# A change to a kernel

A Trainium2 kernel in raw Bass. Each change is traced through the code before it is run; then its result is given, and at the end why.

## The inputs

From the reference program:

~~~python
kernel_name = 'mk_prb_d1_jaxref_r8_28bbe6'
~~~

The reference program's inputs, by name, type and shape:

~~~text
L0_attn_x: float32 [4, 512, 256]
L0_attn_wq: float32 [256, 256]
L0_attn_wk: float32 [256, 256]
L0_attn_wv: float32 [256, 256]
L0_attn_wo: float32 [256, 256]
L0_ffn_gate_w: float32 [64, 256]
L0_ffn_w_gate: float32 [64, 256, 176]
L0_ffn_w_up: float32 [64, 256, 176]
L0_ffn_w_down: float32 [64, 176, 256]
L0_ffn_sw_gate: float32 [256, 352]
L0_ffn_sw_up: float32 [256, 352]
L0_ffn_sw_down: float32 [352, 256]
~~~

## The kernel

This version passes the check below. Parts that the changes do not touch are left out, as marked.

~~~python
from contextlib import ExitStack
import concourse.bass as bass
from concourse import mybir
ALU = mybir.AluOpType
ACT = mybir.ActivationFunctionType
AX = mybir.AxisListType
F32 = mybir.dt.float32
BF16 = mybir.dt.bfloat16
U32 = mybir.dt.uint32
P = 128
B, S, D = 4, 512, 256
T = B * S
NC = T // P
CB = S // P
H, DK = 16, 16
HB = P // DK
E, TOPK, CAP, I = 64, 6, 32, 176
IH = I // 2
IS = 2 * I
EG = P // CAP
NG = E // EG
NU = B * 2
NA = 2 * NU
NT = 6
KQ = NT * DK
KM = KQ + 3
EPS = 1e-5
BIG = 3.0e38
SM = [(0, 128), (128, 128), (256, 96)]
NDV = 2 + 3 * EG
C_ID, C_COS, C_SIN, C_BASE, C_OWN, C_PERM, C_TRI, C_M1, C_M2, C_IDS, C_END = (
    0, 128, 640, 1152, 1216, 1220, 1348, 1476, 1604, 1732, 1764)
def score_fills():
    first = [(qc, h, n) for qc, n in ((0, 4), (1, 2), (2, 1), (3, 1)) for h in range(0, 4, n)]
    second = [(kc, h, n) for kc, n in ((0, 1), (1, 1), (2, 2), (3, 4)) for h in range(0, 4, n)]
    return first, second
FIRST, SECOND = score_fills()
NF = len(FIRST)
PT_OFF = [0, 4 * 512, 4 * (512 + 384), 4 * (512 + 384 + 256)]
PT_W = 4 * (512 + 384 + 256 + 128)
MAX_Q = ((0, 1, 2), (3, 4, 5), (6, 7, 8), (9, 10))
EXP_Q = ((), (0, 1, 2), (3, 4, 5, 6), (7, 8, 9, 10))
def schedule():
    out = [("wT", i) for i in range(5)]
    for c in range(NC):
        out.append(("xT", c))
        if c == CB:
            out.append(("proj", 0))
        if c == 2 * CB:
            out.append(("proj", 1))
        if c >= 1:
            out.append(("lg", c - 1))
    out += [("lg", NC - 1), ("route", 0)]
    out += [("att", (0, q)) for q in range(4)] + [("pos", 0), ("pos", 1), ("weights", 0)]
    out += [("oh", 0), ("oh", 1), ("mT", 0)]
    out += [("att", (1, q)) for q in range(4)]
    out += [("oh", 2), ("mT", 1), ("oh", 3), ("disp", 0), ("wperm", 0), ("slots", 0), ("proj", 2), ("V", 0)]
    for s in range(2, NA + 3):
        experts = []
        for g in (2 * (s - 2), 2 * (s - 2) + 1):
            experts.append([("xg", g), ("gu", g), ("aT", g), ("dn", g)] if g < NG else [])
        fill = []
        if s % 2 == 0 and 4 <= s and s // 2 + 1 < NU:
            fill.append(("proj", s // 2 + 1))
        if s % 4 == 1 and s < NA:
            fill.append(("V", s // 4))
        if 3 <= s < NA + 2 and s % 4 != 2:
            fill.append(("sh", ((s - 3) // 4, (s - 3) % 4)))
        if s >= 6 and s % 4 == 2:
            fill += [("fin", s - 6 + i) for i in range(CB)]
        if s < NA + 2:
            for q in range(4):
                out.append(("att", (s, q)))
                out += experts[0][q:q + 1]
        if s >= 3 and s % 2 == 1 and s < NA + 2:
            out.append(("norm", (s - 3) // 2))
        if s < NA:
            out += fill[:1] + [("mT", s)]
            fill = fill[1:]
        while experts[1] or fill:
            out += experts[1][:1] + fill[:1]
            experts[1], fill = experts[1][1:], fill[1:]
        if 11 <= s < 19:
            out += [("comb", 2 * (s - 11)), ("comb", 2 * (s - 11) + 1)]
        if 13 <= s < 18:
            out += [("store", 2 * (s - 13)), ("store", 2 * (s - 13) + 1)]
    out += [("store", c) for c in range(10, NC)]
    return out
SCHED = schedule()
RING = {"wT": (1, "act"), "xT": (1, "act"), "lg": (1, "act"), "pos": (1, "dve"), "wperm": (1, "act"),
        "proj": (4, "dve"), "V": (2, "act"), "mT": (1, "act"), "xg": (1, "act"), "gu": (1, "dve"),
        "aT": (1, "act"), "dn": (1, "act"), "sh": (2, "dve"), "fin": (1, "dve")}
EARLY_BANKS = 5
def ring_counts():
    fill, emptied, banks, before, count, last = {}, [], [], [], {"act": 0, "dve": 0}, {}
    early = True
    for stage in SCHED:
        early = early and stage[0] != "att"
        if stage[0] in RING:
            fill[stage] = len(emptied)
            k, engine = RING[stage[0]]
            for _ in range(k):
                n = len(emptied)
                count[engine] += 1
                emptied.append((engine, count[engine]))
                banks.append(n % (EARLY_BANKS if early else 2))
                before.append(last.get(banks[n]))
                last[banks[n]] = n
    return fill, emptied, banks, before
FILL, EMPTIED, BANKS, BEFORE = ring_counts()
LAST_EARLY = FILL[("pos", 0)] - 1
def program(nc, x, wq, wk, wv, wo, gate_w, w_gate, w_up, w_down, sw_gate, sw_up, sw_down, const, out):
    xn_rows = nc.dram_tensor("xn_rows", (T, D), F32, kind="Internal").ap()
    y_rows = nc.dram_tensor("y_rows", (1 + E * CAP, D), F32, kind="Internal").ap()
    parts_d = nc.dram_tensor("parts_d", (2, 2, 3, DK, HB, S), BF16, kind="Internal").ap()
    with ExitStack() as ctx:
        def sb(name, shape, dt=F32):
            return ctx.enter_context(nc.sbuf_tensor(name, shape, dt))
        def bank(name):
            return ctx.enter_context(nc.psum_tensor(name, [P, 512], F32))
        def sem(name):
            return ctx.enter_context(nc.semaphore(name))
        cst = sb("cst", [P, C_END])
        cstb = sb("cstb", [P, C_END - C_TRI], BF16)
# ... lines 125 to 134 left out
        acc = sb("acc", [P, NC, D])
# ... lines 136 to 141 left out
        newton = sb("newton", [P, B, CB])
        def carver(region):
            at = [0]
            def carve(n, dt=F32):
                lo = at[0]
                at[0] += n if dt == F32 else n // 2
                return region[:, lo:at[0]] if dt == F32 else region[:, lo:at[0]].bitcast(dt)
            return carve
        probs = sb("probs", [P, PT_W])
        att_mem = sb("att_mem", [P, CB * H * 32 + 2 * S + 3 * S])
        carve = carver(att_mem)
        vhat = carve(CB * H * 32).rearrange("p (c h w) -> p c h w", c=CB, h=H)
        aT = carve(2 * S).rearrange("p (k t) -> p k t", k=2)
        hT = carve(3 * S).rearrange("p (m t) -> p m t", m=3)
        carve = carver(att_mem)
        valid = carve(NC * E).rearrange("p (c e) -> p c e", c=NC)
        key = carve(NC * E).rearrange("p (c e) -> p c e", c=NC)
        pos1 = carve(NC * E, BF16).rearrange("p (c e) -> p c e", c=NC)
        disp = carve(NC * NG * NDV, BF16).rearrange("p (c g n) -> p c g n", c=NC, g=NG)
        carve = carver(att_mem)
        xn = carve(NC * D).rearrange("p (c d) -> p c d", c=NC)
        wgu_mem = sb("wgu_mem", [P, 2 * 2 * EG * 2 * I])
        carve = carver(wgu_mem)
        L = carve(NC * (E + 2)).rearrange("p (c e) -> p c e", c=NC)
        Lrep = carve(NC * (E + 2)).rearrange("p (c e) -> p c e", c=NC)
        mask = carve(NC * E, BF16).rearrange("p (c e) -> p c e", c=NC)
        cum = carve(NC * E, BF16).rearrange("p (c e) -> p c e", c=NC)
        ex = carve(NC * E).rearrange("p (c e) -> p c e", c=NC)
        carve = carver(wgu_mem)
        wraw = carve(8 * D).rearrange("p (w o d) -> p w o d", w=4, o=2)
        top8 = sb("top8", [P, NC, 8])
        negtop = sb("negtop", [P, NC])
        exsum = sb("exsum", [P, NC])
        rsum = sb("rsum", [P, NC])
        slot8 = sb("slot8", [P, NC, 8])
        slotu = sb("slotu", [P, NC, 8], U32)
        got = sb("got", [P, NG, NDV])
        tokf = sb("tokf", [P, NG])
        toku = sb("toku", [P, NG], U32)
        w3 = sb("w3", [P, NG, EG])
        wgot = sb("wgot", [P, NG])
        wslot = sb("wslot", [P, NG])
        xg = sb("xg", [P, 4, D])
        xgT = sb("xgT", [P, 2, 2, P])
        wgu = wgu_mem[:, :].rearrange("p (a g e k i) -> p a g e k i", a=2, g=2, e=EG, k=2)
        wdn = sb("wdn", [P, 2, EG, 2, D])
        onehot = wdn[:, :, :, :, :].rearrange("p a e k d -> p (a e k d)").bitcast(BF16).rearrange(
            "p (n k e) -> p n k e", k=CAP, e=EG)
        th = sb("th", [P, I])
        ga = sb("ga", [P, I])
        hx = sb("hx", [P, I])
        hxT = sb("hxT", [IH, 2, P])
        ys = sb("ys", [P, 2, D])
        zrow = sb("zrow", [1, D])
        tsh = sb("tsh", [P, S])
        gsh = sb("gsh", [P, S])
        rots = sb("rots", [P, 2, 2, S])
        rot1, rot2 = rots[:, 0, :, :], rots[:, 1, :, :]
        parts = sb("parts", [P, 2, 3, S], BF16)
# ... lines 201 to 209 left out
        ysum = wdn_flat[:, 2 * TOPK * D:(2 * TOPK + 1) * D]
        pmax = [bank(f"pmax{i}") for i in range(2)]
        psc = [bank(f"psc{i}") for i in range(2)]
        pO = bank("pO")
        pD = bank("pD")
        ring = [bank(f"ring{i}") for i in range(2)] + psc + [pO]
        c_in = sem("c_in"); w_in = sem("w_in"); sw_in = sem("sw_in")
        x_in = [sem(f"x_in{b}") for b in range(B)]
        xn_out = sem("xn_out")
        const_b = sem("const_b"); pool_set = sem("pool_set"); rotw = sem("rotw")
        var_ready = sem("var_ready"); std_ready = sem("std_ready")
        xn_ready = sem("xn_ready")
        ring_full = sem("ring_full"); act_emptied = sem("act_emptied"); dve_emptied = sem("dve_emptied")
        mask_ready = sem("mask_ready"); negtop_ready = sem("negtop_ready"); ex_ready = sem("ex_ready")
        cum_ready = sem("cum_ready"); onehot_ready = sem("onehot_ready"); onehot_used = sem("onehot_used")
        weights_ready = sem("weights_ready"); got_ready = sem("got_ready")
        slots_ready = sem("slots_ready"); tok_ready = sem("tok_ready")
        xg_in = [sem(f"xg_in{i}") for i in range(4)]
        wgu_in = [sem(f"wgu_in{i}") for i in range(2)]
        wdn_in = [sem(f"wdn_in{i}") for i in range(2)]
        tanh_ready = sem("tanh_ready"); hx_ready = sem("hx_ready")
        y_out = [sem(f"y_out{i}") for i in range(2)]
        z_out = sem("z_out")
        tsh_ready = sem("tsh_ready")
        rot_ready = sem("rot_ready"); parts_ready = sem("parts_ready")
        parts_out = sem("parts_out")
        qk_in = [sem(f"qk_in{i}") for i in range(2)]
        max_full = sem("max_full"); max_emptied = sem("max_emptied"); mp_ready = sem("mp_ready")
# ... lines 238 to 243 left out
        def emptied(eng, stage, k=None):
            n = FILL[stage] + (RING[stage[0]][0] - 1 if k is None else k)
            engine, count = EMPTIED[n]
            eng.wait_ge(act_emptied if engine == "act" else dve_emptied, count)
        def filled(eng, stage, k=0):
            n = FILL[stage] + k
            eng.wait_ge(ring_full, n + 1)
            return ring[BANKS[n]]
        order = {}
        for kind, arg in SCHED:
            order[(kind, arg)] = sum(1 for k2, _ in order if k2 == kind)
        ident = cst[:, C_ID:C_ID + P]
        tri = cstb[:, 0:P]
        mask_qk = cstb[:, P:2 * P]
        mask_kq = cstb[:, 2 * P:3 * P]
        ids = cstb[:, 3 * P:3 * P + 2 * NC].rearrange("p (c t) -> p c t", t=2)
        cosT = cst[:, C_COS:C_COS + S]
        sinT = cst[:, C_SIN:C_SIN + S]
        x_v = x.rearrange("b (c p) d -> b p c d", p=P)
        xn_v = xn_rows.rearrange("(b c p) d -> b p c d", p=P, c=CB)
        out_v = out.rearrange("b (c p) d -> b c p d", p=P)
        def acc_count(c, kind):
            n = 0
            for k2, a2 in SCHED:
                if k2 in ("fin", "comb"):
                    n += 1
                    if k2 == kind and a2 == c:
                        return n
        block = ctx.enter_context(nc.Block())
        @block.sync
        def _(sp):
            sp.dma_start(cst[:, :], const).then_inc(c_in, 16)
            for i, w in enumerate((wq, wk, wv, wo)):
                sp.dma_start(wraw[:, i, :, :], w.rearrange("(o p) d -> p o d", p=P)).then_inc(w_in, 16)
            sp.dma_start(graw[:, :], gate_w).then_inc(w_in, 16)
            for b in range(B):
                sp.dma_start(acc[:, CB * b:CB * b + CB, :], x_v[b]).then_inc(x_in[b], 16)
            sp.dma_start(swg[:, :, :], sw_gate.rearrange("(p k) i -> p k i", k=2)).then_inc(sw_in, 16)
            sp.dma_start(swu[:, :, :], sw_up.rearrange("(p k) i -> p k i", k=2)).then_inc(sw_in, 16)
            for m, (m0, mw) in enumerate(SM):
                sp.dma_start(swd[0:mw, m, :], sw_down[m0:m0 + mw, :]).then_inc(sw_in, 16)
            def load_experts(G):
                buf = G % 2
                if G >= 2:
                    emptied(sp, ("gu", G - 2))
                elif G == 0:
                    sp.wait_ge(weights_ready, 1)
                for i, w in enumerate((w_gate, w_up)):
                    sp.dma_start(wgu[:, buf, i, :, :, :].rearrange("p e k i -> p e (k i)"),
                                 w[EG * G:EG * G + EG].rearrange("e (p k) i -> p e (k i)", k=2)
                                 ).then_inc(wgu_in[buf], 16)
                if G >= 2:
                    emptied(sp, ("dn", G - 2))
                else:
                    sp.wait_ge(onehot_used, 4)
                sp.dma_start(wdn[0:IH, buf, :, :, :].rearrange("p e k d -> p e (k d)"),
                             w_down[EG * G:EG * G + EG].rearrange("e (p k) d -> p e (k d)", k=2)
                             ).then_inc(wdn_in[buf], 16)
            for kind, a in SCHED:
                if kind == "xT" and a % CB == 0:
                    b = a // CB
                    sp.wait_ge(xn_ready, CB * (b + 1))
                    sp.dma_start(xn_v[b], xn[:, CB * b:CB * b + CB, :]).then_inc(xn_out, 16)
                elif kind == "disp":
                    load_experts(0)
                    load_experts(1)
                    sp.wait_ge(pool_set, 1)
                    sp.dma_start(y_rows[0:1, :], zrow[:, :]).then_inc(z_out, 16)
                elif kind == "proj":
                    buf = a % 2
                    sp.wait_ge(parts_ready, a + 1)
                    if a >= 2:
                        sp.wait_ge(qk_in[buf], 9 * 16 * (a // 2))
                    for i in range(2):
                        for t in range(3):
                            sp.dma_start(parts_d[buf, i, t].rearrange("d h n -> h d n"),
                                         parts[:, i, t, :]).then_inc(parts_out, 16)
                    sp.wait_ge(parts_out, 6 * 16 * (a + 1))
                    if a >= 2:
                        sp.wait_ge(sc_full, NF * (2 * a - 2))
                    for t, src in enumerate((0, 0, 0, 1, 1, 2)):
                        sp.dma_start(q6[DK * t:DK * t + DK, buf, :, :], parts_d[buf, 0, src]
                                     ).then_inc(qk_in[buf], 16)
                    for t0, n in ((0, 3), (3, 2), (5, 1)):
                        sp.dma_start(k6[DK * t0:DK * (t0 + n), buf, :, :],
                                     parts_d[buf, 1, 0:n].rearrange("t d h n -> (t d) h n")
                                     ).then_inc(qk_in[buf], 16)
                elif kind == "dn":
                    emptied(sp, ("dn", a))
                    sp.dma_start(y_rows[1 + P * a:1 + P * a + P, :], ys[:, a % 2, :]).then_inc(y_out[a % 2], 16)
                    if a + 2 < NG:
                        load_experts(a + 2)
                elif kind == "store":
                    sp.wait_ge(acc_done, max(acc_count(a, "fin"), acc_count(a, "comb")))
                    sp.dma_start(out_v[a // CB, a % CB], acc[:, a, :]).then_inc(out_done, 16)
            sp.wait_ge(out_done, 16 * NC)
        @block.gpsimd
        def _(pool):
            links = [0]
            def link(ins):
                links[0] += 1
                ins.then_inc(pool_chain, 1)
                pool.wait_ge(pool_chain, links[0])
            nc.gpsimd.memset(zrow[:, :], 0.0).then_inc(pool_set, 1)
            nc.gpsimd.memset(onesb[:, :], 1.0).then_inc(pool_set, 1)
# ... lines 349 to 352 left out
            nc.gpsimd.memset(L[:, :, E:E + 2], BIG).then_inc(pool_set, 1)
            pool.wait_ge(pool_set, 5)
            nc.gpsimd.memset(k6[KQ:P, :, :, :], 1.0).then_inc(pool_set, 1)
            pool.wait_ge(pool_set, 6)
            nc.gpsimd.memset(cum[:, 0, :], 0.0).then_inc(pool_set, 1)
            def gather_tokens(G):
                if G >= 4:
                    emptied(pool, ("xg", G - 4))
                pool.indirect_dma_start(out=xg[:, G % 4, :], out_offset=None, in_=xn_rows,
                                        in_offset=bass.IndirectOffsetOnAxis(ap=toku[:, G:G + 1], axis=0)
                                        ).then_inc(xg_in[G % 4], 16)
            for kind, a in SCHED:
                if kind == "xT" and a == 1:
                    for i in range(2):
                        emptied(pool, ("wT", i))
                        for o in range(2):
                            nc.gpsimd.tensor_copy(wR[:, i, :, o::2], wT[:, i, :, 1 - o::2]).then_inc(rotw, 1)
                elif kind == "proj":
                    for i in range(2):
                        pool.wait_ge(rot_ready, 4 * a + 2 * i + 2)
                        if a >= 1 and i == 0:
                            pool.wait_ge(parts_out, 6 * 16 * a)
                        link(nc.gpsimd.tensor_add(rot1[:, i, :], rot1[:, i, :], rot2[:, i, :]))
                        link(nc.gpsimd.tensor_copy(parts[:, i, 0, :], rot1[:, i, :]))
# ... lines 377 to 380 left out
                                                       ALU.subtract)
                        if i == 0:
                            link(last)
                    last.then_inc(parts_ready, 1)
                elif kind == "disp":
                    pool.wait_ge(tok_ready, 1)
                    pool.wait_ge(xn_out, 16 * B)
                    for G in range(4):
                        gather_tokens(G)
                elif kind == "slots":
                    pool.wait_ge(onehot_used, 4)
                    pool.wait_ge(slots_ready, 1)
                    nc.gpsimd.memset(vhat[:, :, :, :], 0.0).then_inc(pool_set, 1)
                elif kind == "xg" and a + 4 < NG:
                    gather_tokens(a + 4)
                elif kind == "comb":
                    if a == 0:
                        pool.wait_ge(slots_ready, 1)
                        pool.wait_ge(z_out, 16)
                        for i in range(2):
                            pool.wait_ge(y_out[i], 16 * (NG // 2))
                    if a >= 2:
                        pool.wait_ge(gb_used, a - 1)
                    for k in range(TOPK):
                        pool.indirect_dma_start(out=gb[:, a % 2, k, :], out_offset=None, in_=y_rows,
                                                in_offset=bass.IndirectOffsetOnAxis(
                                                    ap=slotu[:, a, k:k + 1], axis=0)
                                                ).then_inc(gb_in[a % 2], 16)
        @block.scalar
        def _(act):
            act.wait_ge(c_in, 16)
            nc.scalar.activation(cstb[:, :], cst[:, C_TRI:C_END], ACT.Copy).then_inc(const_b, 1)
            nc.scalar.activation(identb[:, :], ident, ACT.Copy).then_inc(const_b, 1)
            tanhs = 0
            for kind, a in SCHED:
                if kind == "wT":
                    r = filled(act, (kind, a))
                    if a < 4:
                        nc.scalar.activation(wT[:, a, :, :].rearrange("p k d -> p (k d)"), r[:, :],
                                             ACT.Copy).then_inc(act_emptied, 1)
                    else:
                        nc.scalar.activation(gT[:, :, :].rearrange("p k e -> p (k e)"), r[:, 0:2 * E],
                                             ACT.Copy).then_inc(act_emptied, 1)
                elif kind == "xT":
                    if a == 0:
                        act.wait_ge(var_ready, B)
                        nc.scalar.activation(std[:, :, :], vareps[:, :, :], ACT.Sqrt).then_inc(std_ready, 1)
                    r = filled(act, (kind, a))
                    nc.scalar.activation(xnT[:, :, P * a:P * a + P],
                                         r[:, 0:2 * P].rearrange("p (k t) -> p k t", k=2),
                                         ACT.Copy).then_inc(act_emptied, 1)
                elif kind == "lg":
                    r = filled(act, (kind, a))
                    nc.scalar.activation(L[:, a, 0:E], r[:, 0:E], ACT.Copy).then_inc(act_emptied, 1)
                elif kind == "pos" and a == 0:
                    act.wait_ge(negtop_ready, 1)
                    emptied(act, ("lg", NC - 1))
                    for c in range(NC):
                        nc.scalar.activation(ex[:, c, :], L[:, c, 0:E], ACT.Exp, bias=negtop[:, c:c + 1],
                                             accum_out=exsum[:, c:c + 1]).then_inc(ex_ready, 1)
                elif kind == "V":
                    if a == 0:
                        act.wait_ge(pool_set, 8)
                    else:
                        act.wait_ge(pv_done, CB * 4 * a)
                    for i in range(2):
                        r = filled(act, (kind, a), i)[:, :].rearrange("p (c h2 e d) -> p c h2 e d", c=2, e=2, d=DK)
                        vv = vhat[:, 2 * i:2 * i + 2, :, :].rearrange("p c (h2 e) w -> p c h2 e w", e=2)
                        for cc in range(2):
                            for e in range(2):
                                last = nc.scalar.activation(vv[:, cc, :, e, DK * e:DK * e + DK],
                                                            r[:, cc, :, e, :], ACT.Copy)
                        last.then_inc(act_emptied, 1)
                elif kind == "mT":
                    if a >= 2:
                        act.wait_ge(m_in[a % 2], 48 * (a // 2))
                    r = filled(act, (kind, a))
                    nc.scalar.activation(mrow[:, a % 2, :], r[:, :].bitcast(BF16)[0:12, 0:S],
                                         ACT.Copy).then_inc(act_emptied, 1)
                    emptied(act, (kind, a))
                    for t in range(3):
# ... lines 462 to 474 left out
                elif kind == "xg":
# ... lines 476 to 478 left out
                    nc.scalar.activation(xgT[:, a % 2, :, :].rearrange("p k t -> p (k t)"), r[:, 0:2 * P],
                                         ACT.Copy).then_inc(act_emptied, 1)
                elif kind == "gu":
                    r = filled(act, (kind, a))
# ... lines 483 to 485 left out
                elif kind == "aT":
                    r = filled(act, (kind, a))
                    nc.scalar.activation(hxT[:, :, :].rearrange("p k t -> p (k t)"), r[0:IH, 0:2 * P],
                                         ACT.Copy).then_inc(act_emptied, 1)
                elif kind == "wperm":
                    r = filled(act, (kind, a))
                    nc.scalar.activation(wslot[:, :], r[:, 0:NG], ACT.Copy).then_inc(act_emptied, 1)
                elif kind == "dn":
                    r = filled(act, (kind, a))
# ... lines 495 to 509 left out
        def _(dve):
            links = [0]
            def link(ins):
                links[0] += 1
                ins.then_inc(dve_chain, 1)
                dve.wait_ge(dve_chain, links[0])
            def variances(b):
                dve.wait_ge(x_in[b], 16)
                for c in range(CB):
                    last = nc.vector.bn_stats(st6[:, b, c, :], acc[:, CB * b + c, :])
                link(last)
                for c in range(CB):
                    last = nc.vector.bn_aggr(mv[:, b, c, :], st6[:, b, c, :])
                link(last)
                nc.vector.tensor_scalar(vareps[:, b, :], mv[:, b, :, 1], EPS, None, ALU.add).then_inc(var_ready, 1)
            shs = 0
            for kind, a in SCHED:
                if kind == "xT" and a == 0:
# ... lines 528 to 535 left out
                    for c in range(NC):
                        nc.vector.tensor_scalar(xn[:, c, :], acc[:, c, :], mv[:, c // CB, c % CB, 0:1],
                                                rstd[:, c // CB, c % CB:c % CB + 1], ALU.subtract, ALU.mult
                                                ).then_inc(xn_ready, 1)
                elif kind == "route":
                    emptied(dve, ("lg", NC - 1))
                    dve.wait_ge(pool_set, 7)
                    for c in range(NC):
# ... lines 544 to 546 left out
                    for c in range(NC):
                        last = nc.vector.match_replace(Lrep[:, c, :], top8[:, c, :], L[:, c, :], -BIG)
                    link(last)
                    nc.vector.tensor_tensor(mask[:, :, :], L[:, :, 0:E], Lrep[:, :, 0:E], ALU.is_gt
                                            ).then_inc(mask_ready, 1)
                    dve.wait_ge(mask_ready, 1)
                    for c in range(1, NC):
                        nc.vector.tensor_tensor(cum[:, c, :], cum[:, c - 1, :], mask[:, c - 1, :], ALU.add
                                                ).then_inc(cum_ready, 1)
                        dve.wait_ge(cum_ready, c)
                elif kind == "pos":
                    if a == 0:
                        dve.wait_ge(xn_out, 16 * B)
                        emptied(dve, ("xT", NC - 1))
                    r = filled(dve, (kind, a))[:, :].rearrange("p (c e) -> p c e", e=E)
                    cs = slice(8 * a, 8 * a + 8)
                    base = cst[:, C_BASE:C_BASE + E].rearrange("p (o e) -> p o e", o=1).broadcast_to([P, 8, E])
                    link(nc.vector.scalar_tensor_tensor(valid[:, cs, :], r, float(CAP), mask[:, cs, :],
                                                        ALU.is_lt, ALU.mult))
                    nc.vector.tensor_tensor(key[:, cs, :], r, base, ALU.add)
                    nc.vector.scalar_tensor_tensor(pos1[:, cs, :], r, 1.0, valid[:, cs, :],
                                                   ALU.add, ALU.mult).then_inc(dve_emptied, 1)
                    emptied(dve, (kind, a))
                    link(nc.vector.tensor_tensor(key[:, cs, :], key[:, cs, :], valid[:, cs, :], ALU.mult))
                elif kind == "weights":
                    dve.wait_ge(ex_ready, NC)
                    link(nc.vector.reciprocal(rsum[:, :], exsum[:, :]))
                    rb = rsum[:, :].rearrange("p (c o) -> p c o", o=1).broadcast_to([P, NC, E])
                    link(nc.vector.tensor_tensor(ex[:, :, :], ex[:, :, :], rb, ALU.mult))
                    exg = ex[:, :, :].rearrange("p c (g e) -> p (c g) e", e=EG)
                    dg = disp[:, :, :, :].rearrange("p c g n -> p (c g) n")
                    part = [dg[:, :, 2 + EG * t:2 + EG * t + EG] for t in range(3)]
                    link(nc.vector.tensor_copy(part[0], exg))
                    link(nc.vector.tensor_tensor(exg, exg, part[0], ALU.subtract))
                    link(nc.vector.tensor_copy(part[1], exg))
                    link(nc.vector.tensor_tensor(part[2], exg, part[1], ALU.subtract))
                    idb = ids.rearrange("p c (o t) -> p c o t", o=1).broadcast_to([P, NC, NG, 2])
                    dve.wait_ge(const_b, 1)
                    nc.vector.tensor_copy(disp[:, :, :, 0:2], idb).then_inc(weights_ready, 1)
                elif kind == "oh":
                    if a >= 1:
                        dve.wait_ge(onehot_used, a)
                    src = pos1[:, 4 * a:4 * a + 4, :].rearrange("p c (g e) -> p (c g) e", e=EG)
                    for k in range(CAP):
                        last = nc.vector.tensor_scalar(onehot[:, :, k, :], src, float(k + 1), None, ALU.is_equal)
                    last.then_inc(onehot_ready, 1)
                elif kind == "disp":
                    dve.wait_ge(onehot_used, 4)
                    link(nc.vector.tensor_copy(got[:, :, :].rearrange("p g n -> p (g n)"), pD[:, 0:NG * NDV]))
                    link(nc.vector.scalar_tensor_tensor(tokf[:, :], got[:, :, 0], float(P), got[:, :, 1],
                                                        ALU.mult, ALU.add))
                    nc.vector.tensor_copy(toku[:, :], tokf[:, :]).then_inc(tok_ready, 1)
                    link(nc.vector.tensor_tensor(w3[:, :, :], got[:, :, 2:2 + EG], got[:, :, 2 + EG:2 + 2 * EG], ALU.add))
                    link(nc.vector.tensor_tensor(w3[:, :, :], w3[:, :, :], got[:, :, 2 + 2 * EG:NDV], ALU.add))
                    own = cst[:, C_OWN:C_OWN + EG].rearrange("p (o e) -> p o e", o=1).broadcast_to([P, NG, EG])
                    link(nc.vector.tensor_tensor(w3[:, :, :], w3[:, :, :], own, ALU.mult))
                    nc.vector.tensor_reduce(wgot[:, :], w3[:, :, :], AX.X, ALU.add).then_inc(tok_ready, 1)
                elif kind == "slots":
                    for c in range(NC):
                        last = nc.vector.max(slot8[:, c, :], key[:, c, :])
                    link(last)
                    nc.vector.tensor_copy(slotu[:, :, :], slot8[:, :, :]).then_inc(slots_ready, 1)
                elif kind == "proj":
                    if a == 0:
                        dve.wait_ge(c_in, 16)
                    for i in range(2):
                        if a >= 1 and i == 0:
# ... lines 614 to 688 left out
        def _(pe):
            def wait_emptied(n):
                engine, count = EMPTIED[n]
                pe.wait_ge(act_emptied if engine == "act" else dve_emptied, count)
            def claim(stage, k=0):
                n = FILL[stage] + k
                if BEFORE[n] is not None:
                    wait_emptied(BEFORE[n])
                return ring[BANKS[n]]
# ... lines 698 to 725 left out
            def values_begin(g):
                u = g // 2
                emptied(pe, ("V", u // 2))
                if g % 2 == 0 and u >= 1:
                    pe.wait_ge(norm_done, u)
            def values(g, kc, which):
                u, hg = g // 2, g % 2
                w = S - P * kc
                for n in which:
                    j = n % 4
                    if n == 0:
                        pe.wait_ge(exp_done, NF * g + max(i for i in range(NF) if SECOND[i][0] == kc) + 1)
                    v = vhat[:, kc, HB * (u % 2) + 2 * j + hg, :] if n < 4 else onehat[:, hg, :]
                    dst = pO if n < 4 else pD
                    o = PT_OFF[kc] + w * j
                    last = nc.tensor.matmul(dst[32 * j:32 * j + 32, P * kc:S], v, probs[:, o:o + w],
                                            start=(hg == 0 and kc == 0), stop=(hg == 1 and kc == CB - 1),
                                            skip_group_check=True)
                    if n == 7:
                        last.then_inc(pv_done, 1)
            pe.wait_ge(c_in, 16)
            pe.wait_ge(w_in, 5 * 16)
            for kind, a in SCHED:
                if kind == "wT":
                    r = claim((kind, a))
                    for k in range(2):
                        if a == 4:
                            last = nc.tensor.transpose(r[:, E * k:E * k + E], graw[:, k::2], ident[0:E, 0:E])
                            continue
                        for o in range(2):
                            src = wraw[:, a, o, k::2] if a < 3 else wraw[:, a, o, P * k:P * k + P]
                            last = nc.tensor.transpose(r[:, D * k + P * o:D * k + P * o + P], src, ident)
                    last.then_inc(ring_full, 1)
                elif kind == "xT":
                    r = claim((kind, a))
                    pe.wait_ge(xn_ready, a + 1)
# ... lines 762 to 771 left out
                elif kind == "pos":
                    r = claim((kind, a))
                    pe.wait_ge(const_b, 2)
                    pe.wait_ge(pool_set, 2)
                    pe.wait_ge(cum_ready, NC - 1)
# ... lines 777 to 781 left out
                elif kind == "oh":
                    pe.wait_ge(weights_ready, 1)
                    pe.wait_ge(onehot_ready, a + 1)
                    for c in range(4 * a, 4 * a + 4):
                        for G in range(NG):
                            last = nc.tensor.matmul(
                                pD[:, NDV * G:NDV * G + NDV],
                                onehot[:, (c % 4) * NG + G, :, :].rearrange("p k e -> p (k e)"), disp[:, c, G, :],
                                start=(c == 0 and G == 0), stop=(c == NC - 1), skip_group_check=True)
                    last.then_inc(onehot_used, 1)
                elif kind == "wperm":
                    r = claim((kind, a))
# ... lines 794 to 817 left out
                elif kind == "sh":
                    b, m = a
                    m0, mw = SM[m]
                    pe.wait_ge(sw_in, 5 * 16)
                    for i, w in enumerate((swg, swu)):
                        r = claim((kind, a), i)
# ... lines 824 to 918 left out
_INS = ["L0_attn_x", "L0_attn_wq", "L0_attn_wk", "L0_attn_wv", "L0_attn_wo", "L0_ffn_gate_w", "L0_ffn_w_gate",
        "L0_ffn_w_up", "L0_ffn_w_down", "L0_ffn_sw_gate", "L0_ffn_sw_up", "L0_ffn_sw_down"]
def kernel(**inputs):
# ... lines 922 to 926 left out
    for name in _INS + ["const"]:
        a = constants(_np) if name == "const" else _np.ascontiguousarray(inputs[name])
        arrays[f"in_{name}"] = a
        args.append(nc.dram_tensor(f"in_{name}", a.shape, F32, kind="ExternalInput").ap())
    out = nc.dram_tensor("out0", (B, S, D), F32, kind="ExternalOutput").ap()
# ... lines 932 to 935 left out
~~~

## The check

Each version is built for the chip and then run in the instruction-level simulator with its race detector on. The run must end, and the outputs must be finite and agree with the reference within bounds. A version can fail by a data race, a semaphore race, a deadlock, NaN or inf, wrong values, a read of memory that it has not written, or a refusal by the build. The simulator fills memory that was never written with NaN and refuses most reads of bytes that still belong to an earlier tile.

## Change 1, to the kernel above

~~~diff
--- before.py
+++ after.py
@@ -44,17 +44,13 @@
     out = [("wT", i) for i in range(5)]
     for c in range(NC):
         out.append(("xT", c))
-        if c == CB:
-            out.append(("proj", 0))
-        if c == 2 * CB:
-            out.append(("proj", 1))
         if c >= 1:
             out.append(("lg", c - 1))
-    out += [("lg", NC - 1), ("route", 0)]
-    out += [("att", (0, q)) for q in range(4)] + [("pos", 0), ("pos", 1), ("weights", 0)]
-    out += [("oh", 0), ("oh", 1), ("mT", 0)]
-    out += [("att", (1, q)) for q in range(4)]
-    out += [("oh", 2), ("mT", 1), ("oh", 3), ("disp", 0), ("wperm", 0), ("slots", 0), ("proj", 2), ("V", 0)]
+    out += [("lg", NC - 1), ("proj", 0), ("route", 0), ("V", 0), ("pos", 0), ("pos", 1), ("proj", 1), ("weights", 0)]
+    out += [("sh", (0, 0)), ("att", (0, 0)), ("att", (0, 1)), ("oh", 0), ("att", (0, 2)), ("att", (0, 3)),
+            ("oh", 1), ("sh", (0, 1)), ("mT", 0),
+            ("att", (1, 0)), ("oh", 2), ("att", (1, 1)), ("att", (1, 2)), ("att", (1, 3)), ("sh", (0, 2)), ("mT", 1),
+            ("oh", 3), ("disp", 0), ("proj", 2), ("wperm", 0), ("slots", 0)]
     for s in range(2, NA + 3):
         experts = []
         for g in (2 * (s - 2), 2 * (s - 2) + 1):
@@ -64,7 +60,7 @@
             fill.append(("proj", s // 2 + 1))
         if s % 4 == 1 and s < NA:
             fill.append(("V", s // 4))
-        if 3 <= s < NA + 2 and s % 4 != 2:
+        if 6 < s < NA + 2 and s % 4 != 2:
             fill.append(("sh", ((s - 3) // 4, (s - 3) % 4)))
         if s >= 6 and s % 4 == 2:
             fill += [("fin", s - 6 + i) for i in range(CB)]
@@ -80,11 +76,12 @@
         while experts[1] or fill:
             out += experts[1][:1] + fill[:1]
             experts[1], fill = experts[1][1:], fill[1:]
-        if 11 <= s < 19:
-            out += [("comb", 2 * (s - 11)), ("comb", 2 * (s - 11) + 1)]
-        if 13 <= s < 18:
-            out += [("store", 2 * (s - 13)), ("store", 2 * (s - 13) + 1)]
-    out += [("store", c) for c in range(10, NC)]
+        if 10 <= s:
+            c = 2 * (s - 10)
+            out += [("comb", c - 2), ("comb", c - 1)] if 0 < c <= NC else []
+            out += [("gather", c), ("gather", c + 1)] if c < NC else []
+            out += [("store", c - 4), ("store", c - 3)] if 4 <= c < 16 else []
+    out += [("store", c) for c in range(12, NC)]
     return out
 SCHED = schedule()
 RING = {"wT": (1, "act"), "xT": (1, "act"), "lg": (1, "act"), "pos": (1, "dve"), "wperm": (1, "act"),
@@ -154,19 +151,17 @@
         aT = carve(2 * S).rearrange("p (k t) -> p k t", k=2)
         hT = carve(3 * S).rearrange("p (m t) -> p m t", m=3)
         carve = carver(att_mem)
-        valid = carve(NC * E).rearrange("p (c e) -> p c e", c=NC)
-        key = carve(NC * E).rearrange("p (c e) -> p c e", c=NC)
-        pos1 = carve(NC * E, BF16).rearrange("p (c e) -> p c e", c=NC)
-        disp = carve(NC * NG * NDV, BF16).rearrange("p (c g n) -> p c g n", c=NC, g=NG)
-        carve = carver(att_mem)
         xn = carve(NC * D).rearrange("p (c d) -> p c d", c=NC)
         wgu_mem = sb("wgu_mem", [P, 2 * 2 * EG * 2 * I])
         carve = carver(wgu_mem)
         L = carve(NC * (E + 2)).rearrange("p (c e) -> p c e", c=NC)
+        key = L[:, :, 0:E]
         Lrep = carve(NC * (E + 2)).rearrange("p (c e) -> p c e", c=NC)
+        valid = Lrep[:, :, 0:E]
         mask = carve(NC * E, BF16).rearrange("p (c e) -> p c e", c=NC)
         cum = carve(NC * E, BF16).rearrange("p (c e) -> p c e", c=NC)
         ex = carve(NC * E).rearrange("p (c e) -> p c e", c=NC)
+        pos1 = carve(NC * E, BF16).rearrange("p (c e) -> p c e", c=NC)
         carve = carver(wgu_mem)
         wraw = carve(8 * D).rearrange("p (w o d) -> p w o d", w=4, o=2)
         top8 = sb("top8", [P, NC, 8])
@@ -181,8 +176,13 @@
         w3 = sb("w3", [P, NG, EG])
         wgot = sb("wgot", [P, NG])
         wslot = sb("wslot", [P, NG])
-        xg = sb("xg", [P, 4, D])
-        xgT = sb("xgT", [P, 2, 2, P])
+        exp_mem = sb("exp_mem", [P, 4 * D + 4 * P + 2 * D])
+        carve = carver(exp_mem)
+        xg = carve(4 * D).rearrange("p (a d) -> p a d", a=4)
+        xgT = carve(4 * P).rearrange("p (a k t) -> p a k t", a=2, k=2)
+        ys = carve(2 * D).rearrange("p (a d) -> p a d", a=2)
+        carve = carver(exp_mem)
+        disp = carve(NC * NG * NDV, BF16).rearrange("p (c g n) -> p c g n", c=NC, g=NG)
         wgu = wgu_mem[:, :].rearrange("p (a g e k i) -> p a g e k i", a=2, g=2, e=EG, k=2)
         wdn = sb("wdn", [P, 2, EG, 2, D])
         onehot = wdn[:, :, :, :, :].rearrange("p a e k d -> p (a e k d)").bitcast(BF16).rearrange(
@@ -191,7 +191,6 @@
         ga = sb("ga", [P, I])
         hx = sb("hx", [P, I])
         hxT = sb("hxT", [IH, 2, P])
-        ys = sb("ys", [P, 2, D])
         zrow = sb("zrow", [1, D])
         tsh = sb("tsh", [P, S])
         gsh = sb("gsh", [P, S])
@@ -213,7 +212,7 @@
         pO = bank("pO")
         pD = bank("pD")
         ring = [bank(f"ring{i}") for i in range(2)] + psc + [pO]
-        c_in = sem("c_in"); w_in = sem("w_in"); sw_in = sem("sw_in")
+        id_in = sem("id_in"); c_in = sem("c_in"); w_in = sem("w_in"); sw_in = sem("sw_in")
         x_in = [sem(f"x_in{b}") for b in range(B)]
         xn_out = sem("xn_out")
         const_b = sem("const_b"); pool_set = sem("pool_set"); rotw = sem("rotw")
@@ -272,12 +271,14 @@
         block = ctx.enter_context(nc.Block())
         @block.sync
         def _(sp):
-            sp.dma_start(cst[:, :], const).then_inc(c_in, 16)
+            sp.dma_start(acc[:, 0:CB, :], x_v[0]).then_inc(x_in[0], 16)
+            sp.dma_start(cst[:, 0:C_COS], const[:, 0:C_COS]).then_inc(id_in, 16)
             for i, w in enumerate((wq, wk, wv, wo)):
                 sp.dma_start(wraw[:, i, :, :], w.rearrange("(o p) d -> p o d", p=P)).then_inc(w_in, 16)
             sp.dma_start(graw[:, :], gate_w).then_inc(w_in, 16)
-            for b in range(B):
+            for b in range(1, B):
                 sp.dma_start(acc[:, CB * b:CB * b + CB, :], x_v[b]).then_inc(x_in[b], 16)
+            sp.dma_start(cst[:, C_COS:C_END], const[:, C_COS:C_END]).then_inc(c_in, 16)
             sp.dma_start(swg[:, :, :], sw_gate.rearrange("(p k) i -> p k i", k=2)).then_inc(sw_in, 16)
             sp.dma_start(swu[:, :, :], sw_up.rearrange("(p k) i -> p k i", k=2)).then_inc(sw_in, 16)
             for m, (m0, mw) in enumerate(SM):
@@ -287,7 +288,8 @@
                 if G >= 2:
                     emptied(sp, ("gu", G - 2))
                 elif G == 0:
-                    sp.wait_ge(weights_ready, 1)
+                    sp.wait_ge(slots_ready, 1)
+                    sp.wait_ge(onehot_ready, 4)
                 for i, w in enumerate((w_gate, w_up)):
                     sp.dma_start(wgu[:, buf, i, :, :, :].rearrange("p e k i -> p e (k i)"),
                                  w[EG * G:EG * G + EG].rearrange("e (p k) i -> p e (k i)", k=2)
@@ -304,7 +306,7 @@
                     b = a // CB
                     sp.wait_ge(xn_ready, CB * (b + 1))
                     sp.dma_start(xn_v[b], xn[:, CB * b:CB * b + CB, :]).then_inc(xn_out, 16)
-                elif kind == "disp":
+                elif kind == "slots":
                     load_experts(0)
                     load_experts(1)
                     sp.wait_ge(pool_set, 1)
@@ -384,16 +386,16 @@
                     last.then_inc(parts_ready, 1)
                 elif kind == "disp":
                     pool.wait_ge(tok_ready, 1)
-                    pool.wait_ge(xn_out, 16 * B)
+                    pool.wait_ge(onehot_used, 4)
                     for G in range(4):
                         gather_tokens(G)
-                elif kind == "slots":
-                    pool.wait_ge(onehot_used, 4)
-                    pool.wait_ge(slots_ready, 1)
+                elif kind == "xT" and a == NC - 1:
+                    pool.wait_ge(xn_out, 16 * B)
+                    emptied(pool, (kind, a))
                     nc.gpsimd.memset(vhat[:, :, :, :], 0.0).then_inc(pool_set, 1)
                 elif kind == "xg" and a + 4 < NG:
                     gather_tokens(a + 4)
-                elif kind == "comb":
+                elif kind == "gather":
                     if a == 0:
                         pool.wait_ge(slots_ready, 1)
                         pool.wait_ge(z_out, 16)
@@ -408,8 +410,7 @@
                                                 ).then_inc(gb_in[a % 2], 16)
         @block.scalar
         def _(act):
-            act.wait_ge(c_in, 16)
-            nc.scalar.activation(cstb[:, :], cst[:, C_TRI:C_END], ACT.Copy).then_inc(const_b, 1)
+            act.wait_ge(id_in, 16)
             nc.scalar.activation(identb[:, :], ident, ACT.Copy).then_inc(const_b, 1)
             tanhs = 0
             for kind, a in SCHED:
@@ -432,7 +433,10 @@
                 elif kind == "lg":
                     r = filled(act, (kind, a))
                     nc.scalar.activation(L[:, a, 0:E], r[:, 0:E], ACT.Copy).then_inc(act_emptied, 1)
-                elif kind == "pos" and a == 0:
+                elif kind == "proj" and a == 0:
+                    act.wait_ge(c_in, 16)
+                    nc.scalar.activation(cstb[:, :], cst[:, C_TRI:C_END], ACT.Copy).then_inc(const_b, 1)
+                elif kind == "route":
                     act.wait_ge(negtop_ready, 1)
                     emptied(act, ("lg", NC - 1))
                     for c in range(NC):
@@ -556,8 +560,8 @@
                         dve.wait_ge(cum_ready, c)
                 elif kind == "pos":
                     if a == 0:
-                        dve.wait_ge(xn_out, 16 * B)
-                        emptied(dve, ("xT", NC - 1))
+                        dve.wait_ge(ex_ready, NC)
+                        dve.wait_ge(c_in, 16)
                     r = filled(dve, (kind, a))[:, :].rearrange("p (c e) -> p c e", e=E)
                     cs = slice(8 * a, 8 * a + 8)
                     base = cst[:, C_BASE:C_BASE + E].rearrange("p (o e) -> p o e", o=1).broadcast_to([P, 8, E])
@@ -569,7 +573,6 @@
                     emptied(dve, (kind, a))
                     link(nc.vector.tensor_tensor(key[:, cs, :], key[:, cs, :], valid[:, cs, :], ALU.mult))
                 elif kind == "weights":
-                    dve.wait_ge(ex_ready, NC)
                     link(nc.vector.reciprocal(rsum[:, :], exsum[:, :]))
                     rb = rsum[:, :].rearrange("p (c o) -> p c o", o=1).broadcast_to([P, NC, E])
                     link(nc.vector.tensor_tensor(ex[:, :, :], ex[:, :, :], rb, ALU.mult))
@@ -581,7 +584,7 @@
                     link(nc.vector.tensor_copy(part[1], exg))
                     link(nc.vector.tensor_tensor(part[2], exg, part[1], ALU.subtract))
                     idb = ids.rearrange("p c (o t) -> p c o t", o=1).broadcast_to([P, NC, NG, 2])
-                    dve.wait_ge(const_b, 1)
+                    dve.wait_ge(const_b, 2)
                     nc.vector.tensor_copy(disp[:, :, :, 0:2], idb).then_inc(weights_ready, 1)
                 elif kind == "oh":
                     if a >= 1:
@@ -743,7 +746,7 @@
                                             skip_group_check=True)
                     if n == 7:
                         last.then_inc(pv_done, 1)
-            pe.wait_ge(c_in, 16)
+            pe.wait_ge(id_in, 16)
             pe.wait_ge(w_in, 5 * 16)
             for kind, a in SCHED:
                 if kind == "wT":
~~~

### Trace

1. Hunks in order.
 - `schedule()`: `proj 0`, `V 0`, `pos`, `proj 1`, `sh (0,0..2)` move; the tail becomes `("oh", 3), ("disp", 0), ("proj", 2), ("wperm", 0), ("slots", 0)`.
 - `sh` fill starts at s > 6; a new `gather` kind is split from `comb`, and stores are shifted.
 - Memory: `key`/`valid` alias `L`/`Lrep`, `pos1` moves to `wgu_mem`, `disp` moves to `exp_mem` over `xg`, `xgT`, `ys`.
 - Loads: `const` is split over `id_in` and `c_in`, and x[0] is loaded first.
 - SP: `load_experts(0)` waits `slots_ready` and `onehot_ready`; the trigger moves from `disp` to `slots`.
 - Pool: gathers wait `onehot_used`; the `vhat` memset moves to `xT` 15.
 - ACT: the `cstb` copy moves to `proj 0`, `ex` to `route`.
 - DVE: `pos` waits `ex_ready` and `c_in` and drops `xn_out`; `weights` waits `const_b` 2.
 - PE starts on `id_in`.

2. Aliases in `wgu_mem`. `L` 1056, `Lrep` 1056, `mask` 512, `cum` 512, `ex` 1024, `pos1` 512: 4672 of 5632 floats. Does `key` overwrite L while ACT still reads it? `dve.wait_ge(ex_ready, NC)` precedes it, and match_replace and the mask were DVE work waited on by `mask_ready`. `Lrep` was last read for the mask, also waited. The later expert load waits `slots_ready` (after the last read of `key`) and `onehot_ready` 4 (after the last read of `pos1`). Closed.

3. `exp_mem`: `disp` is 16·16·14 bf16 = 1792 floats, over `xg` 0–1024, `xgT` 1024–1536 and part of `ys`. PE last reads `disp` in `oh` 3. `pool.wait_ge(onehot_used, 4)` stands before the gathers, and `xgT` and `ys` come from those gathers. Closed. Removing `xn_out` from that branch is covered, because Pool waited on it at `xT` 15.

4. `vhat` over `xn`: Pool waits `xn_out` 64 and `emptied xT 15`, so both readers of xn are finished. The count reaches 8 as before: `pool_set` 7 is `cum`, 8 is `vhat`. ACT's `V 0` waits 8. `hT` occupies 3072–4608 of `att_mem`, over xn chunks 12–15, and is now used by `sh (0,0)` early, with DVE's own `xn_out` wait gone. Is it ordered? Fills: wT 0–4, xT and lg 5–36, proj 0 37–40, V 0 41–42, pos 43–44, proj 1 45–48, sh 49–50. Fill 46 is bank 1, so PE's claim waits for fill 41, which ACT empties after `pool_set` 8, hence after `xn_out`. PE's `sh` follows, and DVE takes it through `ring_full`. Ordered.

5. Constants: PE transposes need only `ident`, columns 0–128, under `id_in`. DVE waits `c_in` before `base` and for `proj 0`. `cstb` is copied on ACT at `proj 0`; PE's `pos` waits `const_b` 2, and DVE's `weights` now waits 2. Closed.

6. Early banks. `LAST_EARLY = FILL[("pos", 0)] - 1` is now 42, yet fills 43–50 also use five banks: 47 is psc0, 48 psc1, 49 pO. Can attention reuse psc before DVE empties 47 and 48? The user of `LAST_EARLY` is left out. `EXP_Q[0]` is empty, and the exponent scores subtract the maximum that `mT` delivers, through `m_in`, after DVE's max work on `att (0,q)`. DVE does that work after `proj 1` and `sh (0,0)` in SCHED order. So a chain through `mp_ready`, `mT` and the m DMAs seems to order psc reuse; values into pO come later still. No fault shown here.

7. SP's order around `proj 2`. Formerly it was `disp` (with load_experts(0), (1)), `wperm`, `slots`, `proj 2`. Now SP meets `proj 2` before `slots`, and the loads are under `elif kind == "slots":`. For a = 2 SP executes `if a >= 2: sp.wait_ge(sc_full, NF * (2 * a - 2))`. NF is 1+2+4+4 = 11, so the wait is sc_full ≥ 22. SP cannot issue load_experts(0) until then.

8. When does sc_full reach 22? q6 buffer 0 holds unit 0, that is groups 0 and 1, so 22 means the last exponent score of group 1. Group 1's maximum is taken in `att (1,q)`, and `mT 1` stands after `att (1,3)`. The next attention stage is `att (2,0)`. `EXP_Q` is `((), (0,1,2), (3..6), (7..10))`, so if exponents lag one step, group 1's fills come at `att (2,1)` (sc_full 14), `att (2,2)` (18) and `att (2,3)` (22). The lag fits `s < NA + 2`, `norm` u = 0 after `att (3,3)`, and later `proj 3` placed after `att (4,3)` with wait 44. A larger lag would only be later.

9. What does PE do before `att (2,3)`? For s = 2, `experts[0]` is g = 0, and `out += experts[0][q:q + 1]` gives: att(2,0), xg 0, att(2,1), gu 0, att(2,2), aT 0, att(2,3), dn 0. `gu 0` multiplies by `wgu[:, 0]`, filled only by load_experts(0) through `wgu_in[0]`. PE's wait there is left out, but that semaphore is the load's only completion signal. PE takes stages in order, so it stands at `gu 0` with sc_full at most 14.

10. Could the load be issued elsewhere? The only other call is `load_experts(a + 2)` under `dn`, which is later on SP. Could sc_full rise from another engine? psc is filled by PE matmuls, as the Trainium skill's PSUM page says TensorE alone writes matmul results there. So SP waits for PE's att(2,3), PE waits for SP's load: a closed cycle. In the passing order the loads stood before `proj 2`, so SP's block on sc_full was harmless.

11. Remaining places. Pool at `gather 0` waits `y_out` 16·8 for both halves; s = 10 emits it after `dn` of g = 16 would be past the end, with g = 15 finished at s = 9. `comb` follows its gather one step later, and `gb_used` a − 1 is met because `comb a−2` precedes. Stores wait on `acc_count` of both kinds. These close.

12. Forecast: aliases and constants are ordered by named waits. The moved load behind `proj 2` forms a cycle between SP (`sc_full` ≥ 22) and PE (`gu 0`), independent of timing. The only unseen parts are PE's wait at `gu` and the exact exponent step. A hang is expected; a race over `LAST_EARLY` is the lesser possibility.

Verdict before the run: it deadlocks (chance of passing: 12 in 100).

### Result

The version deadlocked.

~~~text
DeadlockException: Deadlock detected!
simulate(): machine quiescent with 6 timeline(s) still parked — deadlock:
  Core 0: PE waits for SP, SP waits for PE.
  Core 0: PE is stuck at I-4042 (EventSemaphore, just before kernel.py:869): wgu_in0 (Sem132) is 0 and must be >= 32. SP I-131 (DMACopy, kernel.py:294) would add 16, but comes 10 instructions after I-120, where SP is stuck; 15 more instructions would add to it.
  Core 0: SP is stuck at I-120 (DMACopy, kernel.py:327): sc_full (Sem152) is 14 and must be >= 22. PE I-4059 (Matmult, kernel.py:727) would add 1, but comes 14 instructions after I-4042, where PE is stuck; 161 more instructions would add to it.
  Core 0: PL is stuck at I-479 (RegisterMove, just before kernel.py:363): act_emptied (Sem116) is 43 and must be >= 47. ACT I-1118 (Activation, kernel.py:492) would add 1, but comes 9 instructions after I-1104, where ACT is stuck; 66 more instructions would add to it.
  Core 0: ACT is stuck at I-1104 (Activation, kernel.py:489): ring_full (Sem115) is 63 and must be >= 64. PE I-4050 (Matmult, kernel.py:869) would add 1, but comes 8 instructions after I-4042, where PE is stuck; 136 more instructions would add to it.
  Core 0: DVE is stuck at I-2392 (EventSemaphore, just before kernel.py:650): ring_full (Sem115) is 63 and must be >= 64. PE I-4050 (Matmult, kernel.py:869) would add 1, but comes 8 instructions after I-4042, where PE is stuck; 136 more instructions would add to it.
~~~

## Trying a fix

Steps 7 to 10 found this fault: SP is stuck with `sc_full` at 14 against 22, PE with `wgu_in0` at 0 against 32. This repair is to issue both expert loads before SP reaches `proj 2`; ordering it after `slots` does so and keeps the loads' waits.

~~~diff
--- before.py
+++ after.py
@@ -51,5 +51,5 @@
             ("oh", 1), ("sh", (0, 1)), ("mT", 0),
             ("att", (1, 0)), ("oh", 2), ("att", (1, 1)), ("att", (1, 2)), ("att", (1, 3)), ("sh", (0, 2)), ("mT", 1),
-            ("oh", 3), ("disp", 0), ("proj", 2), ("wperm", 0), ("slots", 0)]
+            ("oh", 3), ("disp", 0), ("wperm", 0), ("slots", 0), ("proj", 2)]
     for s in range(2, NA + 3):
         experts = []
~~~

SP now reaches `slots` without passing `proj 2`, so `slots_ready` releases SP's loads before the wait for 22. PE can then pass `gu 0`. Ring counts follow the new order because they are computed from `SCHED`. The remaining risk is a later fault hidden by the hang, in the moved gathers, the shared memory or left-out code that uses `LAST_EARLY`; the named waits make that the smaller possibility. Chance of passing: 84 in 100.

The patched version passed the check.

The run confirms that with `proj` 2 behind `slots` the cycle is gone and no further fault shows in the simulator; the version was not run on a chip. The patch cures the fault and gives up only the early place of `proj` 2. "both expert loads" asks too much: `gu 1` follows `att (2,3)`, so only `load_experts(0)` was in the cycle. Setting SP's branch back to `disp` is another place, untested.

## Why change 1 failed

One engine's instructions are issued in program order, so a wait on SP also holds back every load written behind it. In the code all engines walk one `SCHED`. Change 1 put `proj` 2 before `slots` and moved the loads to `slots`, so SP waited for an `sc_full` that PE raises only behind `gu 0`, and `gu 0` needed the held-back load. Before the change, SP's `disp` branch stood ahead of `proj` 2, so the expert loads were already issued when SP stopped for the exponent scores. A chip would hang likewise (not run).

The trace in hindsight. Steps 7 to 9 decided it and hold.

Step 10 is false in "The only other call is `load_experts(a + 2)` under `dn`": `load_experts(1)` stands too, right behind `load_experts(0)`, for buffer 1 and also after SP's wait, so the result holds.

Steps 8 and 9 rested on left-out lines, the one-step lag of `EXP_Q` and PE's wait at `gu`; the message settles both. Step 6's doubt over `LAST_EARLY` is only partly settled: the patched version still gives 42, and its check reported no race, but the line that uses it is left out.

To carry over. When loads move to a later stage of a shared schedule, list the waits that the issuing engine now meets before them, and check whether whatever must satisfy each wait needs those loads first, directly or through another engine.
